# A change to a kernel

A Trainium2 kernel in Tile. Each change is traced through the code before it is run; then its result is given, and at the end why.

## The inputs

The reference program's inputs, by name, type and shape:

~~~text
L0_attn_x: float32 [8, 512, 256]
L0_attn_w_gate: float32 [256, 4]
L0_attn_w_q: float32 [256, 128]
L0_attn_w_k: float32 [4, 256, 128]
L0_attn_w_v: float32 [4, 256, 256]
L0_attn_w_gk1: float32 [4, 256, 16]
L0_attn_w_gk2: float32 [4, 16, 128]
L0_attn_b_gk: float32 [4, 128]
L0_attn_w_ks: float32 [256, 128]
L0_attn_w_vs: float32 [256, 256]
L0_attn_w_gk1s: float32 [256, 16]
L0_attn_w_gk2s: float32 [16, 128]
L0_attn_b_gks: float32 [128]
L0_attn_w_g: float32 [256, 256]
L0_attn_w_o: float32 [256, 256]
L0_attn_norm_w: float32 [64]
L0_ffn_Ws: float32 [256, 8]
L0_ffn_bs: float32 [8]
L0_ffn_W1: float32 [8, 256, 1024]
L0_ffn_b1: float32 [8, 1024]
L0_ffn_W2: float32 [8, 1024, 256]
L0_ffn_b2: float32 [8, 256]
~~~

## The kernel

This version passes the check below. Parts that the changes do not touch are left out, as marked.

~~~python
from contextlib import ExitStack
import concourse.bass as bass
import concourse.tile as tile
from concourse import mybir
from concourse._compat import with_exitstack
F32 = mybir.dt.float32
I32 = mybir.dt.int32
BF16 = mybir.dt.bfloat16
AF = mybir.ActivationFunctionType
ALU = mybir.AluOpType
AX = mybir.AxisListType
P = 128
B, S, D = 8, 512, 256
NC = S // P
# ... lines 15 to 17 left out
H, HK, HV = 4, 32, 64
DK, DV = H * HK, H * HV
M = 4
# ... lines 21 to 27 left out
CH = 64
# ... lines 29 to 35 left out
E, F = 8, 1024
K = N // E
NJ = K // P
NF = F // P
ROW = D + E
# ... lines 41 to 75 left out
def _constants():
# ... lines 77 to 79 left out
    c = {
# ... lines 81 to 95 left out
        "apart": np.tile((np.arange(S) % CH != 0)[None, :], (P, 1)),
# ... lines 97 to 144 left out
):
    nc = tc.nc
    PSUM = bass.MemoryType.PSUM
    out_rows = out.rearrange("b s d -> (b s) d")
# ... lines 149 to 156 left out
    def aux(name):
        return psum["mm"].tile([P, 512], F32, tag="aux", bufs=2, name=name)
    def acc_bank(name):
        return psum["acc"].tile([P, 512], F32, tag="acc", name=name)
    def two_banks(name):
        return psum["mm"].tile([P, 2, 512], F32, tag="pair", bufs=1, name=name)
# ... lines 163 to 165 left out
    keep = cpool.tile([P, CH], I32, name="keep")
# ... lines 167 to 170 left out
    ident, ones = C("ident"), C("ones")
    mhalf = cpool.tile([P, H * NC], F32, name="mhalf")
    nc.gpsimd.memset(mhalf, -0.5)
    rows = dpool.tile([N, ROW], F32, name="rows")
    rows_v = rows.rearrange("(n p) f -> p n f", p=P)
    prob = cpool.tile([P, 2, E, NT // 2], F32, name="prob")
    nc.scalar.preload_act_table_set("natural_log_exp_and_others")
# ... lines 178 to 190 stand in the diff
        return mv, inv_sqrt(pool, mv[:, :, 1], 1.0, n, f"ln_{name}")
    def normalised(src, dst, mv, r):
        for c in range(src.shape[1]):
            nc.vector.tensor_scalar(
                dst[:, c, 0:D], src[:, c, :], mv[:, c, 0:1], r[:, c : c + 1], ALU.subtract, ALU.mult
# ... lines 196 to 198 left out
    def transposed(dst, src, name, bank=aux):
        for k in range(2):
            tp = bank(f"tp_{name}_{k}")
            for c in range(NC):
                nc.tensor.transpose(tp[:, c * P : (c + 1) * P], src[:, c, k * P : (k + 1) * P], ident)
            if k == 0:
                nc.vector.tensor_copy(dst[:, k, :], tp)
            else:
                nc.scalar.copy(dst[:, k, :], tp)
    wp = ctx.enter_context(tc.tile_pool(name="wp", bufs=1))
    wg = wp.tile([P, 2, DV + M], F32, name="wg")
# ... lines 210 to 248 left out
    def gate_and_logits(bp, sp, up, b, xnT):
        gate = bp.tile([P, NC, DV], F32, tag="gate", name=f"gate_{b}")
# ... lines 251 to 264 left out
            ls = up.tile([P, NC // 2 * DV], F32, tag="sq", name=f"ls_{b}_{i}")
# ... lines 266 to 273 left out
    def routing(sp, b, lg):
# ... lines 275 to 282 left out
        ahead = sp.tile([P, NC, M, M], F32, tag="ahead", name=f"ahead_{b}")
        tie = sp.tile([P, NC, M, M], F32, tag="tie", name=f"tie_{b}")
# ... lines 285 to 320 left out
    def head_norms(sp, up, b, halves):
        ms = sp.tile([P, NC, H], F32, tag="ms", name=f"ms_{b}")
        for i in range(NC // 2):
            sq = up.tile([P, 2, DV], F32, tag="sq", name=f"sq_{b}_{i}")
# ... lines 325 to 332 left out
    def projected_out(up, b, xt, halves, gate, ri):
        for i in range(NC // 2):
            og = up.tile([P, 2, DV], F32, tag="og", name=f"og_{b}_{i}")
# ... lines 336 to 342 left out
            tp = aux(f"otp_{b}_{i}")
# ... lines 344 to 348 left out
            ot = up.tile([P, 4 * P], F32, tag="ot", name=f"ot_{b}_{i}")
# ... lines 350 to 363 left out
    def expert_inputs(bp, sp, b, xt):
        xr = bp.tile([P, NC, ROW], F32, tag="xn", name=f"xr_{b}")
# ... lines 366 to 368 left out
        rp = aux(f"rp_{b}")
# ... lines 370 to 378 left out
        re = sp.tile([P, NC, E], F32, tag="re", name=f"re_{b}")
# ... lines 380 to 385 left out
        rm = sp.tile([P, NC], F32, tag="rm", name=f"rm_{b}")
        nc.vector.tensor_reduce(rm, re, AX.X, ALU.max)
        nc.vector.tensor_tensor(re, re, rm.unsqueeze(2).to_broadcast([P, NC, E]), ALU.subtract)
        nc.scalar.activation(re, re, AF.Exp)
        nc.vector.tensor_reduce(rm, re, AX.X, ALU.add)
        nc.vector.reciprocal(rm, rm)
        nc.vector.tensor_tensor(xr[:, :, D:], re, rm.unsqueeze(2).to_broadcast([P, NC, E]), ALU.mult)
        lo = b * NC % (NT // 2)
        nc.vector.tensor_copy(prob[:, b * 2 // B, :, lo : lo + NC].rearrange("p e c -> p c e"), xr[:, :, D:])
        nc.sync.dma_start(out=rows_v[:, b * NC : (b + 1) * NC, :], in_=xr)
    def finish(bp, sp, up, b, xt, halves, gate):
        ri = head_norms(sp, up, b, halves)
        projected_out(up, b, xt, halves, gate, ri)
        expert_inputs(bp, sp, b, xt)
    NG = 1 + M // 2
    far = cpool.tile([P, B * NG * NCH], F32, name="far")
    squares = cpool.tile([P, 2 * NS + 1], F32, name="squares")
    def attention_by_chunks():
        with ExitStack() as actx:
            wc = actx.enter_context(tc.tile_pool(name="wc", bufs=1))
# ... lines 406 to 412 stand in the diff
            load(0)
            load_weights()
            at = wc.tile([P, NCH // 2, H, CH], F32, name="at")
            nc.gpsimd.memset(at, 0.0)
            vbuf = [wc.tile([P, NC, 2, DV], F32, name=f"vals{i}") for i in range(2)]
            for t in vbuf:
                for i in range(2):
                    nc.gpsimd.memset(t[(1 - i) * CH : (2 - i) * CH, :, i, :], 0.0)
# ... lines 421 to 428 stand in the diff
            nc.vector.tensor_scalar(row_of, C("token")[:, :NC], 1.0, None, ALU.add)
            wgk = wc.tile([P, 2, NS, DK], F32, name="wgk")
            def low_rank(m):
                tp = bank(f"w1t_{m}")
                for k in range(2):
                    nc.tensor.transpose(tp[:LOW, k * P : (k + 1) * P], wgk1[:, k, m, :], ident)
                w1t = up.tile([LOW, 2 * P], F32, tag="w1t", name=f"w1t_{m}")
                nc.vector.tensor_copy(w1t, tp[:LOW, : 2 * P])
# ... lines 437 to 446 left out
            def gathered(dst, table, ids):
                nc.gpsimd.indirect_dma_start(
                    out=dst, out_offset=None, in_=table, in_offset=bass.IndirectOffsetOnAxis(ap=ids, axis=0)
                )
            def turned(dst, src, name, pair=True):
                n = src.shape[1]
                both = two_banks(f"tp_{name}") if pair else None
                for k in range(2):
                    tp = both[:, k, :] if pair else aux(f"tp_{name}_{k}")
                    for c in range(n):
                        nc.tensor.transpose(tp[:, c * P : (c + 1) * P], src[:, c, k * P : (k + 1) * P], ident)
                    if not pair:
                        nc.scalar.copy(dst[:, k, :], tp[:, : n * P])
                if pair:
                    nc.scalar.copy(dst, both[:, :, : n * P])
            def a_moments(b):
                state[b]["of_a"] = moments(sp, state[b]["x"], f"a{b}")
            def a_rows(b):
                q = state[b]
                q["xn"] = bp.tile([P, NC, D], F32, tag="xn", name=f"xn_{b}")
                normalised(q["x"], q["xn"], *q["of_a"])
                q["xrows"] = dpool.tile([1 + S, D], F32, name=f"xrows_{b}")
                nc.sync.dma_start(out=q["xrows"][0:1, :], in_=zero)
                nc.sync.dma_start(out=q["xrows"][1:, :].rearrange("(c p) d -> p c d", p=P), in_=q["xn"])
                q["yrows"] = dpool.tile([1 + M * CAP, DV], F32, name=f"yrows_{b}")
                nc.sync.dma_start(out=q["yrows"][0:1, :], in_=zero)
            def a_turned(b, pair=True):
                q = state[b]
                q["xT"] = bp.tile([P, 2, S], F32, tag="xT", bufs=4, name=f"xnT_{b}")
# ... lines 476 to 482 stand in the diff
                        nc.tensor.matmul(
                            gp[:, : DV + M],
                            lhsT=q["xT"][:, k, c * P : (c + 1) * P],
# ... lines 486 to 489 left out
                    nc.scalar.copy(q["gate"][:, c, :], gp[:, : DV + M])
            def silu_log(b, i):
                q = state[b]
                ls = q["ls", i] = up.tile([P, NC // 2, DV], F32, tag="sq", name=f"ls_{b}_{i}")
                nc.scalar.activation(ls, q["gate"][:, 2 * i : 2 * i + 2, :DV], AF.Abs)
                nc.scalar.activation(ls, ls, AF.Exp, scale=-1.0)
                nc.scalar.activation(ls, ls, AF.Ln, bias=1.0)
            def silu_sum(b, i):
                q = state[b]
                ls = q["ls", i]
                nc.vector.scalar_tensor_tensor(ls, q["gate"][:, 2 * i : 2 * i + 2, :DV], 0.0, ls, ALU.min, ALU.subtract)
            def silu_exp(b, i):
                nc.scalar.activation(state[b]["ls", i], state[b]["ls", i], AF.Exp)
            def silu(b, i):
                q = state[b]
                gf = q["gate"][:, 2 * i : 2 * i + 2, :DV]
                nc.vector.tensor_tensor(gf, gf, q["ls", i], ALU.mult)
            def chosen(b):
                q = state[b]
                lg_in = q["gate"][:, :, DV:]
                mx = sp.tile([P, NC], F32, tag="mx", name=f"mx_{b}")
                nc.vector.tensor_reduce(mx, lg_in, AX.X, ALU.max)
                lg = sp.tile([P, NC, M], F32, tag="lg", name=f"lg_{b}")
                nc.vector.tensor_tensor(lg, lg_in, mx.unsqueeze(2).to_broadcast([P, NC, M]), ALU.subtract)
                nc.vector.tensor_scalar(lg, lg, LN_TINY, None, ALU.max)
                q["ex"] = sp.tile([P, NC, M], F32, tag="ex", name=f"ex_{b}")
# ... lines 516 to 523 stand in the diff
                nc.vector.tensor_tensor(
                    tie.rearrange("p c m j -> p c (m j)"), tie.rearrange("p c m j -> p c (m j)"), lower, ALU.mult
                )
                nc.vector.tensor_tensor(ahead, ahead, tie, ALU.add)
                sel = q["sel"] = sp.tile([P, NC, M], F32, tag="sel", name=f"sel_{b}")
                nc.vector.tensor_reduce(sel, ahead, AX.X, ALU.add)
# ... lines 530 to 534 left out
            def counted(b):
                q = state[b]
# ... lines 537 to 616 left out
            def kept_tokens(b, *pairs):
                q = state[b]
                for n in pairs:
                    if n % 2 == 0:
                        q["xc", n // 2] = bp.tile([P, NC, D], F32, tag="xc", name=f"xc_{b}_{n // 2}")
                    src = bp.tile([P, 2], I32, tag="src", bufs=4, name=f"src_{b}_{n}")
# ... lines 623 to 625 left out
            def output_places(b):
                q = state[b]
# ... lines 628 to 631 left out
                nc.vector.tensor_reduce(tot, rw, AX.X, ALU.add)
                nc.vector.reciprocal(tot, tot)
                nc.vector.tensor_tensor(rw, rw, tot.unsqueeze(2).to_broadcast([P, NC, M]), ALU.mult)
                nc.vector.tensor_tensor(rw, rw, kept, ALU.mult)
                at_row = sp.tile([P, NC, M], F32, tag="at_row", name=f"at_row_{b}")
                nc.vector.tensor_tensor(
# ... lines 638 to 649 stand in the diff
                nc.vector.tensor_tensor(at_row, at_row, rw, ALU.mult)
                nc.vector.tensor_reduce(wts[:, 0, :], at_row, AX.X, ALU.add)
                nc.vector.tensor_reduce(wts[:, 1, :], rw, AX.X, ALU.add)
                nc.vector.tensor_tensor(wts[:, 1, :], wts[:, 1, :], wts[:, 0, :], ALU.subtract)
            def outputs_of(b, *tiles):
                q = state[b]
                for c in tiles:
                    y = q["y", c] = bp.tile([P, 2, DV], F32, tag="y", bufs=NC, name=f"y_{b}_{c}")
                    dst = bp.tile([P, 2], I32, tag="dst", bufs=4, name=f"dst_{b}_{c}")
                    nc.vector.tensor_copy(dst, q["two"][:, :, c])
                    for i in range(2):
                        gathered(y[:, i, :], q["yrows"], dst[:, i : i + 1])
            HALVES = range(NC // 2)
            def combined(b, halves=HALVES):
                q = state[b]
                for j in halves:
                    for c in (2 * j, 2 * j + 1):
                        o = q["o"][:, c, :]
                        for i in range(2):
                            nc.vector.scalar_tensor_tensor(
                                o, q["y", c][:, i, :], q["wts"][:, i, c : c + 1], o, ALU.mult, ALU.add
                            )
# ... lines 672 to 677 stand in the diff
                    ms = sp.tile([P, 2 * H], F32, tag="ms", name=f"ms_{b}_{j}")
                    nc.vector.tensor_reduce(ms, q["sq", j].rearrange("p c (h v) -> p (c h) v", h=H), AX.X, ALU.add)
                    q["ri", j] = inv_sqrt(sp, ms, 1.0 / HV, 2 * H, f"o{b}_{j}")
            def o_gated(b, halves=HALVES):
                q = state[b]
                for j in halves:
                    og = q["og", j] = up.tile([P, 2, DV], F32, tag="og", name=f"og_{b}_{j}")
                    nc.vector.tensor_tensor(
                        og.rearrange("p c (h v) -> p (c h) v", h=H),
                        q["o"][:, 2 * j : 2 * j + 2, :].rearrange("p c (h v) -> p (c h) v", h=H),
                        q["ri", j].unsqueeze(2).to_broadcast([P, 2 * H, HV]),
                        ALU.mult,
                    )
# ... lines 691 to 706 stand in the diff
                    yp = q["yp", j] = aux(f"yp_{b}_{j}")
                    for i in range(2):
                        for k in range(2):
                            n = 2 * i + k
                            nc.tensor.matmul(
                                yp[:, i * D : (i + 1) * D],
                                lhsT=q["ot"][:, j, n * P : (n + 1) * P],
# ... lines 714 to 717 left out
            def residual(b, halves=HALVES):
                q = state[b]
# ... lines 720 to 722 left out
                cs = slice(2 * halves[0], 2 * halves[-1] + 2)
                nc.sync.dma_start(out=out[b].rearrange("(c p) d -> p c d", p=P)[:, cs, :], in_=q["x"][:, cs, :])
            def f_moments(b, halves=HALVES):
                for j in halves:
                    state[b]["of_f", j] = moments(sp, state[b]["x"][:, 2 * j : 2 * j + 2, :], f"f{b}_{j}")
            def f_rows(b, halves=HALVES):
                q = state[b]
                if halves[0] == 0:
                    q["xr"] = bp.tile([P, NC, ROW], F32, tag="xn", name=f"xr_{b}")
                for j in halves:
                    cs = slice(2 * j, 2 * j + 2)
                    normalised(q["x"][:, cs, :], q["xr"][:, cs, :], *q["of_f", j])
            def f_turned(b, halves=HALVES):
                q = state[b]
                if halves[0] == 0:
                    q["xrT"] = bp.tile([P, 2, S], F32, tag="xrT", bufs=1, name=f"xrT_{b}")
                cs = slice(2 * halves[0], 2 * halves[-1] + 2)
# ... lines 740 to 746 stand in the diff
                            rp[:, c * E : (c + 1) * E],
                            lhsT=q["xrT"][:, k, c * P : (c + 1) * P],
                            rhs=wsel[:, k, :],
                            start=(k == 0),
                            stop=(k == 1),
                        )
# ... lines 753 to 773 stand in the diff
                lo = b * NC % (NT // 2) + c0
                nc.vector.tensor_copy(prob[:, b * 2 // B, :, lo : lo + n].rearrange("p e c -> p c e"), xr[:, :, D:])
                nc.sync.dma_start(out=rows_v[:, b * NC + c0 : b * NC + c0 + n, :], in_=xr)
# ... lines 777 to 791 stand in the diff
                    for m, ts in [(M, slice(0, S))] if same else self.mems:
                        for k in range(2):
                            nc.tensor.matmul(
                                pp[:, ts], lhsT=w(k, m), rhs=self.xT[:, k, ts], start=(k == 0), stop=(k == 1)
                            )
                    return pp
                def tokens(self):
                    u = self.u
                    if self.gi == 0:
                        return
                    self.xT = bp.tile([P, 2, S], F32, tag="xT", bufs=4, name=f"xcT_{u}")
                    turned(self.xT, state[self.b]["xc", self.gi - 1], f"c{u}", False)
                def gates(self):
                    u = self.u
                    if self.gi == 0:
                        self.xT = state[self.b]["xT"]
                    zp = self.projected(lambda k, m: wgk[:, k, m, :], "zp", False)
                    self.az = az = up.tile([P, S], F32, tag="az", bufs=1, name=f"az_{u}")
                    self.rz = rz = up.tile([P, S], F32, tag="rz", bufs=1, name=f"rz_{u}")
# ... lines 811 to 816 left out
                def values(self):
                    self.vals = vbuf[self.i % 2]
                    for i in range(NC // 2):
# ... lines 820 to 831 left out
                        for j in range(2):
                            js = slice(j * CH, (j + 1) * CH)
                            nc.scalar.copy(
                                self.vals[js, 2 * i : 2 * i + 2, j, :], vp[js, :].rearrange("p (c f) -> p c f", c=2)
                            )
                def decays(self):
                    u, b, gi = self.u, self.b, self.gi
                    gs, rz = self.az, self.rz
                    nc.vector.tensor_tensor(rz, rz, gs, ALU.add)
                    nc.vector.tensor_tensor_scan(gs, C("apart"), rz, 0.0, ALU.mult, ALU.add)
                    g3 = gs.rearrange("p (c t) -> p c t", t=CH)
                    mid = up.tile([P, NCH], F32, tag="mid", name=f"mid_{u}")
                    nc.vector.tensor_copy(mid, g3[:, :, CH // 2 - 1])
                    nc.vector.tensor_tensor(g3, g3, mid.unsqueeze(2).to_broadcast([P, NCH, CH]), ALU.subtract)
                    self.ka = up.tile([P, S], F32, tag="ka", bufs=1, name=f"ka_{u}")
                    nc.scalar.activation(self.ka, gs, AF.Exp, scale=1.0 / GATE_NORM)
                    self.qa = up.tile([P, S], F32, tag="qa", name=f"qa_{u}")
# ... lines 849 to 855 stand in the diff
                    used = NCH // r - 1
                    nc.scalar.activation(
                        self.wm.rearrange("p v (r c) -> p v r c", r=r)[:, :, :, :used],
                        step.rearrange("p (r c) -> p r c", r=r)[:, :, :used].unsqueeze(1).to_broadcast([P, HV, r, used]),
# ... lines 860 to 867 left out
                def heads_apart(self):
                    self.qh = qh = up.tile([P, 2, S], F32, tag="qh", name=f"qh_{self.u}")
                    for i in range(2):
                        nc.scalar.activation(qh[:, i, :], self.qa, AF.Copy, scale=C("odd")[:, i : i + 1])
                def scores(self):
                    u, ka = self.u, self.ka
                    pair = two_banks(f"sc_{u}")
                    sc = [pair[:, g, :].rearrange("p (n h t) -> p n h t", h=2, t=CH) for g in range(2)]
                    half = CH // 2
                    for c in range(NCH):
                        i, p = c % 2, c // 2
                        for r in range(2):
                            lo = c * CH + r * half
                            js = slice(i * CH + r * half, i * CH + (r + 1) * half)
# ... lines 882 to 895 left out
                def turned_keys(self):
                    tp = bank(f"ktp_{self.u}")
# ... lines 898 to 901 left out
                def direct(self):
                    self.op = [acc_bank(f"op_{self.u}_{g}").rearrange("p (n f) -> p n f", f=P) for g in range(2)]
                    for i in range(2):
                        for c in range(NCH):
                            p, js = c // 2, slice(c % 2 * CH, (c % 2 + 1) * CH)
                            for g in range(2):
                                h = 2 * g + i
                                nc.tensor.matmul(
# ... lines 910 to 914 left out
                                    skip_group_check=True,
                                )
                def states(self):
# ... lines 918 to 920 left out
                    for p in range(NC):
                        for h in range(H):
                            hs = slice(h * HK, (h + 1) * HK)
                            nc.tensor.matmul(
                                kvs[hs, 2 * p : 2 * p + 2, :],
                                lhsT=kn[:, p * P + h * HK : p * P + (h + 1) * HK],
                                rhs=vals[:, p, :, h * HV : (h + 1) * HV],
# ... lines 928 to 930 left out
                    us = up.tile([P, HV, NCH], F32, tag="us", bufs=1, name=f"us_{u}")
                    nc.vector.tensor_tensor_scan(
                        us.rearrange("p v c -> p (v c)"),
                        kv,
                        self.wm.rearrange("p v c -> p (v c)"),
# ... lines 936 to 939 left out
                    self.st = up.tile([P, NCH, 2, HV], F32, tag="st", bufs=1, name=f"st_{u}")
                    for i in range(2):
                        nc.scalar.activation(
                            self.st[:, :, i, :], us.rearrange("p v c -> p c v"), AF.Copy, scale=C("odd")[:, i : i + 1]
# ... lines 944 to 949 stand in the diff
                            nc.tensor.matmul(
                                self.op[g][self.half(g, c), c // 2, :],
                                lhsT=self.qa[hs, c * CH : (c + 1) * CH],
                                rhs=self.st[hs, c - 1].rearrange("p i v -> p (i v)"),
                                start=False,
# ... lines 955 to 960 stand in the diff
                        nc.vector.tensor_copy(og[i * CH : (i + 1) * CH, :, P:], self.op[1][self.half(1, i)])
                    if gi == 0:
                        state[b]["o"] = og
                        return
                    nc.sync.dma_start(
                        out=state[b]["yrows"][1 + (gi - 1) * S : 1 + gi * S, :].rearrange("(n p) f -> p n f", p=P), in_=og
                    )
            def weight_square(n):
                w = wq if n == 2 * NS else (wk, wv)[n % 2][:, :, n // 2, :]
                size = 2 * (DV if n % 2 and n < 2 * NS else DK)
# ... lines 971 to 977 stand in the diff
            def put(i, slot, rank, fn, *args):
                slots.setdefault((i, slot), []).append((rank, fn, args))
# ... lines 980 to 995 stand in the diff
                put(i - 2, "A", 1, counted, b)
                put(i - 2, "V", 0, placed, b)
                put(i - 2, "D", 0, who_product, b)
                put(i - 2, "S", 0, own_rows, b)
                put(i - 2, "Y", 0, spread_product, b)
                put(i - 2, "W", 1, kept_rows, b)
                put(i - 2, "W", 1, kept_tokens, b, 0)
                put(i - 2, "W", 6, kept_tokens, b, 1)
                put(i - 1, "V", 3, kept_tokens, b, 2)
                put(i - 1, "W", 0, kept_tokens, b, 3)
                put(i - 2, "W", 5, output_places, b)
                for n in range(2):
                    put(NG * b - 2, "X", 2, silu_log, b, n)
# ... lines 1009 to 1033 stand in the diff
                if i > 0:
                    if n:
                        n.gates()
                    run(i, "A")
# ... lines 1038 to 1040 left out
                    run(i, "V")
                g.scores()
                g.turned_keys()
                if i > 0:
                    run(i, "B")
                    if n:
                        n.decays()
                    run(i, "X")
                g.direct()
                run(i, "D")
                g.states()
                run(i, "S")
# ... lines 1053 to 1093 left out
            a_moments(1)
            a_rows(1)
            output_places(0)
            b1p = bank("b1p")
            nc.tensor.transpose(b1p[:, : E * NF], b1r, ident[: E * NF, : E * NF])
            nc.vector.tensor_copy(b1s, b1p[:, : E * NF])
            for i in range(2):
                silu_log(0, i)
                silu_sum(0, i)
                silu_exp(0, i)
                silu(0, i)
            in_turn(groups[0])
# ... lines 1106 to 1119 stand in the diff
            bp = actx.enter_context(tc.tile_pool(name="bpb", bufs=2))
            sp = actx.enter_context(tc.tile_pool(name="spb", bufs=2))
            up = actx.enter_context(tc.tile_pool(name="upb", bufs=1))
            xp = actx.enter_context(tc.tile_pool(name="xpb", bufs=3))
            xs = {0: load_x(xp, 0)}
# ... lines 1125 to 1130 left out
            more = wb_.tile([P, P + DV], F32, name="more")
# ... lines 1132 to 1136 left out
            at = [wb_.tile([P, H, P], F32, name=f"atb{i}") for i in range(n_at)]
            qbd = [wb_.tile([P, H, S], F32, name=f"qbd{i}") for i in range(n_q)]
            low_t = [wb_.tile([ONE_ROW + 1, S], F32, name=f"low_t{i}") for i in range(2)]
# ... lines 1140 to 1144 left out
            for b in range(B):
# ... lines 1146 to 1152 left out
                gate, lg = gate_and_logits(bp, sp, up, b, xnT)
# ... lines 1154 to 1190 left out
                for m in range(NS):
# ... lines 1192 to 1269 left out
                    tp = bank(f"ktp_{u}")
# ... lines 1271 to 1274 left out
                    state = [None]
# ... lines 1276 to 1286 left out
                    for c in range(NC):
                        cs = slice(c * P, (c + 1) * P)
# ... lines 1289 to 1292 left out
                        for l, size in enumerate(BLOCKS):
                            n, half = P // size, size // 2
# ... lines 1295 to 1304 left out
                        for l, size in enumerate(BLOCKS):
                            n, half = P // size, size // 2
# ... lines 1307 to 1332 left out
                        for h in range(H):
                            nc.tensor.matmul(
# ... lines 1335 to 1339 left out
                                skip_group_check=True,
                            )
                        if c > 0:
                            nc.tensor.matmul(
# ... lines 1344 to 1348 left out
                                skip_group_check=True,
                            )
                finish(bp, sp, up, b, xt, op, gate)
    def experts(way, beside=None):
        with ExitStack() as ectx:
            tk = ectx.enter_context(tc.tile_pool(name=f"tk{way}", bufs=1))
# ... lines 1355 to 1379 left out
            nc.vector.tensor_copy(same, C("same"))
# ... lines 1381 to 1430 left out
            one = ones[:, 0:1].to_broadcast([P, 2 * P])
# ... lines 1432 to 1482 left out
            idx = tk.tile([P, E * NJ], I32, name=f"idx{way}")
# ... lines 1484 to 1486 left out
            def find_tokens(e):
# ... lines 1488 to 1503 left out
                nc.vector.tensor_scalar(num[:, :, 1, :], oa, C("token")[:, 0:1], None, ALU.mult)
                who = found[e] = bank(f"who_{e}{way}")
                for n in range(NT):
                    j = n % 4
                    nc.tensor.matmul(
# ... lines 1509 to 1513 left out
                        skip_group_check=True,
                    )
            def found_tokens(e):
# ... lines 1517 to 1527 left out
                part = fp.tile([P, 2, NJ], F32, tag="part", name=f"part_{e}{way}")
                nc.vector.tensor_reduce(part, pick.rearrange("p k (u i) -> p k i u", u=4), AX.X, ALU.add)
                nc.vector.scalar_tensor_tensor(
                    idx[:, e * NJ : (e + 1) * NJ], part[:, 0, :], float(P), part[:, 1, :], ALU.mult, ALU.add
                )
            def gather(e, behind=None):
                xg = fp.tile([P, NJ, ROW], F32, tag="xg", name=f"xg_{e}{way}")
                for j in range(NJ):
                    i = e * NJ + j
                    ins = nc.gpsimd.indirect_dma_start(
                        out=xg[:, j, :],
                        out_offset=None,
                        in_=rows,
                        in_offset=bass.IndirectOffsetOnAxis(ap=idx[:, i : i + 1], axis=0),
                    ).ins
# ... lines 1543 to 1548 stand in the diff
                for k in range(2):
                    tp = bank(f"tp_e{e}_{k}{way}")
                    for j in range(NJ):
                        nc.tensor.transpose(
                            tp[:, j * P : (j + 1) * P], xgs[e][:, j, k * P : (k + 1) * P], ident
                        )
                    ins = (nc.vector.tensor_copy if k == 0 else nc.scalar.copy)(xgTs[e][:, k, :], tp).ins
                return ins
            digits(slice(0, 1))
# ... lines 1558 to 1560 left out
            digits(slice(1, E))
# ... lines 1562 to 1564 left out
            for e in range(E):
                if e + 2 < E:
                    weights[e + 2] = load_expert(e + 2)
                if e > 0 and e + 1 < E:
# ... lines 1569 to 1581 left out
                if e + 2 < E:
                    find_tokens(e + 2)
                for j in range(NJ):
                    if j == 1 and e + 2 < E:
                        found_tokens(e + 2)
                    if j == 2 and e + 1 < E:
                        turned_tokens(e + 1)
                    yp = aux(f"eyp_{e}_{j}{way}")
                    for f in range(NF):
                        nc.tensor.matmul(
                            yp[:, :D],
                            lhsT=hT[:, f, j * P : (j + 1) * P],
                            rhs=w2[:, f, :],
                            start=(f == 0),
                            stop=(f == NF - 1),
                        )
# ... lines 1598 to 1611 stand in the diff
        nc.vector.tensor_reduce(bad[:, 0:1], far, AX.X, ALU.max)
        nc.vector.tensor_scalar(bad[:, 0:1], bad[:, 0:1], REACH * GATE_NORM, None, ALU.is_gt)
        nc.vector.tensor_reduce(bad[:, 1:2], squares, AX.X, ALU.add)
        n_bad = bank("n_bad")
# ... lines 1616 to 1618 left out
    with ExitStack() as pctx:
        psum_pools(pctx, "", 2)
        attention_by_chunks()
        experts("", first_way_failed)
    n = nc.values_load(bad_i[0:1, 0:1], min_val=0, max_val=P + 1)
    with tc.If(n > 0), ExitStack() as pctx:
        psum_pools(pctx, "_2", 4)
        attention_by_blocks()
        experts("_2")
# ... lines 1628 to 1673 left out
~~~

## The check

Each version is built for the chip and then run in the instruction-level simulator with its race detector on. The run must end, and the outputs must be finite and agree with the reference within bounds. A version can fail by a data race, a semaphore race, a deadlock, NaN or inf, wrong values, a read of memory that it has not written, or a refusal by the build. The simulator fills memory that was never written with NaN and refuses most reads of bytes that still belong to an earlier tile. Tile gives a tile its slot at its first write; tiles of one tag take their slots in the order in which the code first writes them, while other ready work may be reordered; a deadlock over slots is found when the kernel is built. The race detector takes semaphore waits and drains, with what follows from them, as order. Queue order serves between TensorE's matmuls and transposes, except in the row-tile case below; on another engine it does not order a compute instruction's write after an earlier compute instruction's read, whatever the distance. It also counts as data races, when nothing orders them, two engines on one PSUM bank and 32-partition quadrant, reads included; two matmuls from different row tiles of one tiling mode into one bank and quadrant; and two Pool instructions in which different Q7 cores both read or both write the same 16 partitions, the cores being counted from each operand's start partition. A wait on an engine's compute instruction covers its earlier compute instructions. Most reads of SBUF or PSUM bytes last written under another tensor's name are refused, padding included.

## Change 1, to the kernel above

~~~diff
--- before.py
+++ after.py
@@ -178,13 +178,13 @@
     def inv_sqrt(pool, sums, scale, n, name):
         v = pool.tile([P, n], F32, tag="isq_v", name=f"isq_v_{name}")
         nc.vector.tensor_scalar(v, sums, scale, EPS, ALU.mult, ALU.add)
-        r = pool.tile([P, n], F32, tag="isq_r", name=f"isq_r_{name}")
+        r = pool.tile([P, n], F32, tag="isq_r", bufs=4, name=f"isq_r_{name}")
         nc.gpsimd.tensor_tensor(r, v, mhalf[:, :n], ALU.pow)
         return r
     def moments(pool, src, name):
         n = src.shape[1]
         st = pool.tile([P, n, 6], F32, tag="ln_st", name=f"ln_st_{name}")
-        mv = pool.tile([P, n, 2], F32, tag="ln_mv", name=f"ln_mv_{name}")
+        mv = pool.tile([P, n, 2], F32, tag="ln_mv", bufs=4, name=f"ln_mv_{name}")
         for c in range(n):
             nc.vector.bn_stats(st[:, c, :], src[:, c, :])
             nc.vector.bn_aggr(mv[:, c, :], st[:, c, :])
@@ -406,7 +406,7 @@
             bp = actx.enter_context(tc.tile_pool(name="bp", bufs=2))
             sp = actx.enter_context(tc.tile_pool(name="sp", bufs=2))
             up = actx.enter_context(tc.tile_pool(name="up", bufs=2))
-            xp = actx.enter_context(tc.tile_pool(name="xp", bufs=4))
+            xp = actx.enter_context(tc.tile_pool(name="xp", bufs=5))
             state = [{} for _ in range(B)]
             def load(b):
                 state[b]["x"] = load_x(xp, b)
@@ -421,8 +421,7 @@
             wms = [wc.tile([P, HV, NCH], F32, name=f"wm{i}") for i in range(NG)]
             for t in wms:
                 nc.gpsimd.memset(t, 0.0)
-            zero = wc.tile([1, D], F32, name="zero")
-            nc.gpsimd.memset(zero, 0.0)
+            zero = vbuf[0][CH : CH + 1, 0, 0, :]
             nbgk = wc.tile([P, NS], F32, name="nbgk")
             nc.vector.tensor_scalar(nbgk, bgk, -1.0, None, ALU.mult)
             row_of = wc.tile([P, NC], F32, name="row_of")
@@ -476,7 +475,7 @@
                 turned(q["xT"], q["xn"], f"a{b}", pair)
             def gate_products(b):
                 q = state[b]
-                q["gate"] = bp.tile([P, NC, DV + M], F32, tag="gate", bufs=3, name=f"gate_{b}")
+                q["gate"] = bp.tile([P, NC, DV + M], F32, tag="gate", bufs=4, name=f"gate_{b}")
                 for c in range(NC):
                     gp = aux(f"gp_{b}_{c}")
                     for k in range(2):
@@ -516,8 +515,8 @@
                 nc.scalar.activation(q["ex"], lg, AF.Exp)
                 other = lg.unsqueeze(2).to_broadcast([P, NC, M, M])
                 own = lg.unsqueeze(3).to_broadcast([P, NC, M, M])
-                ahead = sp.tile([P, NC, M, M], F32, tag="ahead", name=f"ahead_{b}")
-                tie = sp.tile([P, NC, M, M], F32, tag="tie", name=f"tie_{b}")
+                ahead = sp.tile([P, NC, M, M], F32, tag="ahead", bufs=1, name=f"ahead_{b}")
+                tie = sp.tile([P, NC, M, M], F32, tag="tie", bufs=1, name=f"tie_{b}")
                 nc.vector.tensor_tensor(ahead, other, own, ALU.is_gt)
                 nc.vector.tensor_tensor(tie, other, own, ALU.is_equal)
                 lower = C("lower").unsqueeze(1).to_broadcast([P, NC, M * M])
@@ -638,12 +637,12 @@
                     at_row, kept, C("first_row").unsqueeze(1).to_broadcast([P, NC, M]), ALU.mult
                 )
                 nc.vector.tensor_tensor(at_row, at_row, minus, ALU.subtract)
-                two = sp.tile([P, 2, NC], F32, tag="two", bufs=3, name=f"two_{b}")
+                two = sp.tile([P, 2, NC], F32, tag="two", bufs=4, name=f"two_{b}")
                 nc.vector.tensor_reduce(two[:, 0, :], at_row, AX.X, ALU.max)
                 nc.vector.tensor_reduce(two[:, 1, :], at_row, AX.X, ALU.add)
                 nc.vector.tensor_tensor(two[:, 1, :], two[:, 1, :], two[:, 0, :], ALU.subtract)
                 q["two"] = two
-                wts = q["wts"] = bp.tile([P, 2, NC], F32, tag="wts", name=f"wts_{b}")
+                wts = q["wts"] = bp.tile([P, 2, NC], F32, tag="wts", bufs=3, name=f"wts_{b}")
                 nc.vector.tensor_tensor(
                     at_row, at_row, two[:, 0, :].unsqueeze(2).to_broadcast([P, NC, M]), ALU.is_equal
                 )
@@ -672,6 +671,34 @@
                     sq = q["sq", j] = up.tile([P, 2, DV], F32, tag="sq", name=f"sq_{b}_{j}")
                     half = q["o"][:, 2 * j : 2 * j + 2, :]
                     nc.gpsimd.tensor_tensor(sq, half, half, ALU.mult)
+            def y_sums(b, *tiles):
+                q = state[b]
+                if tiles[0] == 0:
+                    q["ysum"] = bp.tile([P, NC, DV], F32, tag="o_s", name=f"ysum_{b}")
+                for c in tiles:
+                    y = q["y", c]
+                    nc.vector.tensor_scalar(y[:, 0, :], y[:, 0, :], q["wts"][:, 0, c : c + 1], None, ALU.mult)
+                    nc.vector.scalar_tensor_tensor(
+                        q["ysum"][:, c, :], y[:, 1, :], q["wts"][:, 1, c : c + 1], y[:, 0, :], ALU.mult, ALU.add
+                    )
+            def squares_and_gates(b, halves=HALVES):
+                q = state[b]
+                for j in halves:
+                    cs = slice(2 * j, 2 * j + 2)
+                    q["sq", j] = up.tile([P, 2, DV], F32, tag="sq", name=f"sq_{b}_{j}")
+                    q["og", j] = up.tile([P, 2, DV], F32, tag="og", name=f"og_{b}_{j}")
+                    for g in range(2):
+                        fs = slice(g * P, (g + 1) * P)
+                        half = q["op"][g][:, cs, :]
+                        nc.scalar.activation(q["sq", j][:, :, fs], half, AF.Square)
+                        nc.vector.tensor_tensor(q["og", j][:, :, fs], half, q["gate"][:, cs, fs], ALU.mult)
+            def o_scaled(b, halves=HALVES):
+                q = state[b]
+                for j in halves:
+                    og = q["og", j].rearrange("p c (h v) -> p (c h) v", h=H)
+                    nc.vector.tensor_tensor(
+                        og, og, q["ri", j].unsqueeze(2).to_broadcast([P, 2 * H, HV]), ALU.mult
+                    )
             def o_norms(b, halves=HALVES):
                 q = state[b]
                 for j in halves:
@@ -691,16 +718,20 @@
                     nc.vector.tensor_tensor(og, og, q["gate"][:, 2 * j : 2 * j + 2, :DV], ALU.mult)
             def o_turned(b, halves=HALVES):
                 q = state[b]
-                both = two_banks(f"otp_{b}_{halves[0]}")
+                apart = b >= B - 2
                 if halves[0] == 0:
                     q["ot"] = up.tile([P, 2, 4 * P], F32, tag="ot", bufs=1, name=f"ot_{b}")
+                both = None if apart else two_banks(f"otp_{b}")
                 for j in halves:
+                    tp = aux(f"otp_{b}_{j}") if apart else both[:, j, :]
                     for n in range(4):
                         nc.tensor.transpose(
-                            both[:, j, n * P : (n + 1) * P], q["og", j][:, n // 2, n % 2 * P : (n % 2 + 1) * P], ident
+                            tp[:, n * P : (n + 1) * P], q["og", j][:, n // 2, n % 2 * P : (n % 2 + 1) * P], ident
                         )
-                js = slice(halves[0], halves[-1] + 1)
-                nc.scalar.copy(q["ot"][:, js, :], both[:, js, :])
+                    if apart:
+                        nc.scalar.copy(q["ot"][:, j, :], tp)
+                if not apart:
+                    nc.scalar.copy(q["ot"], both)
             def o_projected(b, halves=HALVES):
                 q = state[b]
                 for j in halves:
@@ -740,7 +771,7 @@
                 turned(q["xrT"][:, :, cs.start * P : cs.stop * P], q["xr"][:, cs, :], f"f{b}_{halves[0]}")
             def f_logits(b, halves=HALVES):
                 q = state[b]
-                rp = q["rp"] = aux(f"rp_{b}_{halves[0]}")
+                rp = q["rp", halves[0]] = aux(f"rp_{b}_{halves[0]}")
                 for c in range(2 * halves[0], 2 * halves[-1] + 2):
                     for k in range(2):
                         nc.tensor.matmul(
@@ -753,21 +784,21 @@
             def f_exps(b, halves=HALVES):
                 q = state[b]
                 c0, n = 2 * halves[0], 2 * len(halves)
-                re = q["re"] = sp.tile([P, n, E], F32, tag="re", name=f"re_{b}_{c0}")
+                re = q["re", halves[0]] = sp.tile([P, n, E], F32, tag="re", name=f"re_{b}_{c0}")
                 nc.vector.tensor_tensor(
                     re,
-                    q["rp"][:, c0 * E : (c0 + n) * E].rearrange("p (c e) -> p c e", c=n),
+                    q["rp", halves[0]][:, c0 * E : (c0 + n) * E].rearrange("p (c e) -> p c e", c=n),
                     bsel.unsqueeze(1).to_broadcast([P, n, E]),
                     ALU.add,
                 )
-                rm = q["rm"] = sp.tile([P, n], F32, tag="rm", name=f"rm_{b}_{c0}")
+                rm = q["rm", halves[0]] = sp.tile([P, n], F32, tag="rm", name=f"rm_{b}_{c0}")
                 nc.vector.tensor_reduce(rm, re, AX.X, ALU.max)
                 nc.vector.tensor_tensor(re, re, rm.unsqueeze(2).to_broadcast([P, n, E]), ALU.subtract)
                 nc.scalar.activation(re, re, AF.Exp)
             def f_shares(b, halves=HALVES):
                 q = state[b]
                 c0, n = 2 * halves[0], 2 * len(halves)
-                re, rm, xr = q["re"], q["rm"], q["xr"][:, c0 : c0 + n, :]
+                re, rm, xr = q["re", halves[0]], q["rm", halves[0]], q["xr"][:, c0 : c0 + n, :]
                 nc.vector.tensor_reduce(rm, re, AX.X, ALU.add)
                 nc.vector.reciprocal(rm, rm)
                 nc.vector.tensor_tensor(xr[:, :, D:], re, rm.unsqueeze(2).to_broadcast([P, n, E]), ALU.mult)
@@ -777,15 +808,15 @@
             class Group:
                 def __init__(self, i, b, gi):
                     self.i, self.b, self.gi = i, b, gi
+                    self.sums = gi == 0 and b >= B - 2
                     self.u = f"{b}_{gi}"
                     if gi == 0:
                         self.mems, self.runs = [(M, slice(0, S))], [range(NCH)]
                     else:
                         self.mems = [(2 * gi - 2 + i, slice(i * CAP, (i + 1) * CAP)) for i in range(2)]
                         self.runs = [range(i * NCH // 2, (i + 1) * NCH // 2) for i in range(2)]
-                @staticmethod
-                def half(g, c):
-                    i = c % 2 if g == 0 else 1 - c % 2
+                def half(self, g, c):
+                    i = c % 2 if g == 0 or self.sums else 1 - c % 2
                     return slice(i * CH, (i + 1) * CH)
                 def projected(self, w, name, same):
                     pp = bank(f"{name}_{self.u}")
@@ -849,7 +880,7 @@
                     nc.scalar.activation(self.qa, gs, AF.Exp, scale=-1.0 / GATE_NORM)
                     lo = (b * NG + gi) * NCH
                     nc.vector.tensor_tensor(far[:, lo : lo + NCH], mid, g3[:, :, CH - 1], ALU.max)
-                    self.wm = wms[gi]
+                    self.wm = wms[gi if self.i < n_groups - 1 else 1]
                     step = up.tile([P, NCH], F32, tag="step", name=f"step_{u}")
                     nc.vector.tensor_tensor(step[:, : NCH - 1], g3[:, : NCH - 1, CH - 1], mid[:, 1:], ALU.add)
                     r = len(self.runs)
@@ -944,6 +975,16 @@
                         )
                 def carried(self):
                     u, b, gi = self.u, self.b, self.gi
+                    if self.sums:
+                        for g in range(2):
+                            nc.tensor.matmul(
+                                self.op[g],
+                                lhsT=ident,
+                                rhs=state[b]["ysum"][:, :, g * P : (g + 1) * P],
+                                start=False,
+                                stop=False,
+                                skip_group_check=True,
+                            )
                     for c in (c for run in self.runs for c in run[1:]):
                         for g in range(2):
                             hs = slice(g * P // 2, (g + 1) * P // 2)
@@ -955,6 +996,9 @@
                                 stop=True,
                                 skip_group_check=True,
                             )
+                    if self.sums:
+                        state[b]["op"] = self.op
+                        return
                     og = bp.tile([P, NC, DV], F32, tag="o_s" if gi == 0 else "o_m", name=f"o_{u}")
                     nc.scalar.copy(og[:, :, :P], self.op[0])
                     for i in range(2):
@@ -971,7 +1015,8 @@
                 sq = up.tile([P, 2 * DV], F32, tag="og", name=f"wsq_{n}")
                 sqv = sq[:, :size].rearrange("p (k f) -> p k f", k=2)
                 nc.scalar.activation(sqv, w, AF.Square, accum_out=squares[:, n : n + 1])
-            kinds = [(b, gi) for b in range(B - 1) for gi in range(NG)] + [(B - 1, gi) for gi in (1, 2, 0)]
+            kinds = [(b, gi) for b in range(B - 2) for gi in range(NG)]
+            kinds += [(b, gi) for b in (B - 2, B - 1) for gi in (1, 2)] + [(B - 2, 0), (B - 1, 0)]
             groups = [Group(i, *kind) for i, kind in enumerate(kinds)]
             n_groups = len(groups)
             slots = {}
@@ -980,16 +1025,18 @@
             def run(i, slot):
                 for _, fn, args in sorted(slots.pop((i, slot), []), key=lambda w: w[0]):
                     fn(*args)
+            def at_group(b, gi):
+                return kinds.index((b, gi))
             for g in groups[2:]:
                 put(g.i - 2, "B", 0, g.tokens)
             for n in range(2 * NS + 1):
                 put(n + 1, "X", 9, weight_square, n)
             for b in range(1, B):
-                i = NG * b - (b == B - 1)
+                i = at_group(b, 1) - 1
                 if b > 1:
-                    put(NG * b - 6, "W", 1, load, b)
-                    put(NG * b - 5, "W", 4, a_moments, b)
-                    put(NG * b - 5, "W", 9, a_rows, b)
+                    put(i - 6, "W", 1, load, b)
+                    put(i - 5, "W", 4, a_moments, b)
+                    put(i - 5, "W", 9, a_rows, b)
                 put(i - 3, "A", 0, a_turned, b, b < B - 1)
                 put(i - 3, "B", 1, gate_products, b)
                 put(i - 3, "W", 2, chosen, b)
@@ -1009,25 +1056,41 @@
                     put(NG * b - 2, "W", 7, silu_sum, b, n)
                     put(NG * b - 1, "X", 2, silu_exp, b, n)
                     put(NG * b - 1, "W", 1, silu, b, n)
-            for b in range(B - 1):
-                i = NG * b + 2
+            for b in range(B):
+                i = at_group(b, 2)
                 put(i, "W", 8, outputs_of, b, 0)
                 put(i + 1, "V", 3, outputs_of, b, 1)
                 put(i + 1, "X", 0, outputs_of, b, 2)
                 put(i + 1, "Y", 1, outputs_of, b, 3)
-                put(i + 1, "W", 4, combined, b)
-                put(i + 2, "V", 1, o_norms, b)
-                put(i + 2, "W", 2, o_gated, b)
-                put(i + 3, "A", 1, o_turned, b)
-                put(i + 3, "B", 2, o_projected, b)
-                put(i + 3, "W", 2, residual, b)
-                put(i + 3, "W", 3, f_moments, b)
-                put(i + 4, "W", 0, f_rows, b)
-                put(i + 5, "A", 0, f_turned, b)
-                put(i + 5, "B", 2, f_logits, b)
-                put(i + 5, "W", 0, f_exps, b)
-                put(i + 5, "W", 3, f_shares, b)
-            put(n_groups - 2, "W", 9, outputs_of, B - 1, *range(NC))
+                if b < B - 2:
+                    put(i + 1, "W", 4, combined, b)
+                    put(i + 2, "V", 1, o_norms, b)
+                    put(i + 2, "W", 2, o_gated, b)
+                    put(i + 3, "A", 1, o_turned, b)
+                    put(i + 3, "B", 2, o_projected, b)
+                    put(i + 3, "X" if b == B - 4 else "W", 2, residual, b)
+                    put(i + 3, "W", 3, f_moments, b)
+                    put(i + 4, "W", 0, f_rows, b)
+                    put(i + 5, "A", 0, f_turned, b)
+                    put(i + 5, "B", 2, f_logits, b)
+                    put(i + 5, "W", 0, f_exps, b)
+                    put(i + 5, "W", 3, f_shares, b)
+            b, i = B - 2, at_group(B - 2, 0)
+            put(i - 1, "W", 5, y_sums, b, 0, 1)
+            put(i, "V", 0, y_sums, b, 2, 3)
+            put(i, "W", 1, squares_and_gates, b)
+            put(i, "W", 2, o_norms, b)
+            put(i + 1, "V", 0, y_sums, B - 1, 0, 1)
+            put(i + 1, "B", 0, o_scaled, b)
+            put(i + 1, "D", 0, y_sums, B - 1, 2, 3)
+            put(i + 1, "S", 0, o_turned, b)
+            put(i + 1, "Y", 0, o_projected, b)
+            put(i + 1, "Y", 1, residual, b)
+            put(i + 1, "Y", 2, f_moments, b)
+            for n, work in enumerate((f_rows, f_turned, f_logits, f_exps, f_shares)):
+                put(i + 1, "W", 1 + n, work, b)
+            for n in HALVES:
+                put(i + 1, "W", 0, squares_and_gates, B - 1, range(n, n + 1))
             def in_turn(g):
                 i = g.i
                 n = groups[i + 1] if i + 1 < n_groups else None
@@ -1106,14 +1169,13 @@
             with tc.manual_schedule():
                 for g in groups[1:]:
                     in_turn(g)
-            for i, slot in sorted(slots):
-                run(i, slot)
-            for work in (combined, o_norms, o_gated, o_turned, o_projected, residual, f_moments, f_rows, f_turned):
-                for j in HALVES:
-                    work(B - 1, range(j, j + 1))
-            for j in HALVES:
-                for work in (f_logits, f_exps, f_shares):
-                    work(B - 1, range(j, j + 1))
+                assert not slots
+                for work in (
+                    o_norms, o_scaled, o_turned, o_projected, residual,
+                    f_moments, f_rows, f_turned, f_logits, f_exps, f_shares,
+                ):
+                    for j in HALVES:
+                        work(B - 1, range(j, j + 1))
     def attention_by_blocks():
         with ExitStack() as actx:
             wb_ = actx.enter_context(tc.tile_pool(name="wb", bufs=1))
@@ -1543,6 +1605,22 @@
                     if behind is not None:
                         tc.add_manual_dep(ins, behind.name, mybir.DependencyInfo(mybir.DependencyClass.Sync, mybir.DependencyReason.DATA), reason="not beside the first expert's begin")
                 return xg
+            added = {}
+            def add_to_tokens(e, j, y):
+                i = e * NJ + j
+                ins = nc.gpsimd.indirect_dma_start(
+                    out=out_rows,
+                    out_offset=bass.IndirectOffsetOnAxis(ap=idx[:, i : i + 1], axis=0),
+                    in_=y,
+                    in_offset=None,
+                    compute_op=ALU.add,
+                ).ins
+                for k in range(j):
+                    tc.declare_no_dep(ins, added[e, k], reason="tokens of one expert differ")
+                for k in range(NJ):
+                    if e > 0:
+                        tc.add_manual_dep(ins, added[e - 1, k].name, mybir.DependencyInfo(mybir.DependencyClass.Sync, mybir.DependencyReason.DATA), reason="a token may have both experts")
+                added[e, j] = ins
             xgs, xgTs = {}, {}
             def turned_tokens(e):
                 xgTs[e] = fp.tile([P, 2, K], F32, tag="xgT", name=f"xgT_{e}{way}")
@@ -1598,14 +1676,7 @@
                     y = yo.tile([P, D], F32, tag="y", name=f"y_{e}_{j}{way}")
                     nc.vector.tensor_tensor(y, yp[:, :D], b2s[:, e, :], ALU.add)
                     nc.vector.tensor_scalar(y, y, xg[:, j, D + e : D + e + 1], None, ALU.mult)
-                    i = e * NJ + j
-                    nc.gpsimd.indirect_dma_start(
-                        out=out_rows,
-                        out_offset=bass.IndirectOffsetOnAxis(ap=idx[:, i : i + 1], axis=0),
-                        in_=y,
-                        in_offset=None,
-                        compute_op=ALU.add,
-                    )
+                    add_to_tokens(e, j, y)
     bad = cpool.tile([P, 2], F32, name="bad")
     bad_i = cpool.tile([P, 1], I32, name="bad_i")
     def first_way_failed():
~~~

### Trace

1. The diff, in order.
   - `isq_r` and `ln_mv` go from 2 to 4 slots.
   - `xp` goes from 4 to 5.
   - `zero` becomes a view of `vbuf[0]`.
   - `gate` goes to 4, `ahead` and `tie` to 1, `two` to 4, `wts` to 3.
   - New `y_sums` (tag `o_s`), `squares_and_gates` (tags `sq`, `og`, both acc banks) and `o_scaled`.
   - `o_turned` uses `aux` banks for b >= 6.
   - `rp`, `re` and `rm` are keyed by half.
   - `Group.sums` and `half` change; `wm` of the last group moves; `carried` gets an identity matmul.
   - The group order, the slot table and the tail change.
   - `add_to_tokens` edits dependencies.

2. `zero = vbuf[0][CH : CH + 1, 0, 0, :]`. With i=0 the memset clears partitions 64..127 at index 0, so partition 64, index 0 holds 256 zeros, which is D and also DV. Does `values` overwrite it? It writes `self.vals[js, ..., j, :]`: j=0 touches partitions 0..63 and j=1 touches index 1. The bytes stay zero.

3. Order of groups. b=0..5 fill 0..17; then (6,1)=18, (6,2)=19, (7,1)=20, (7,2)=21, (6,0)=22, (7,0)=23. `at_group(b,1)-1` gives 3b for b<=5, 17 for b=6 and 19 for b=7. For b=7: `gate_products` 16 B, `chosen` 16 W, `counted` 17 A, first `kept_tokens` 17 W1, `tokens` of group 20 at 18 B. Each producer precedes its reader.

4. Slots of `xp`. x_6 is loaded at 11 W1 and can take x_1's slot (last read 9 W0). x_7 is loaded at 13 W1 and takes x_2's (`f_rows` 12 W0). Both are free in time.

5. Tag `xT`, 4 slots. xT_6 (14 A) lives to group 22, xT_7 (16 A) to group 23. At 16 B, `tokens` of 18 comes beside the tile of 17. Is the tile of 16 still held? Scores of 16 need its projections before `run(i, "B")`, and `n.gates()` ran in turn 15. The place of `values` is left out; if it stands before B, four are live. Must a ring reuse xT_6? The old order already held xT_7 over more than four first writes, so free slots are picked, not a ring.

6. Tag `xn`, 2 slots: xr_2 (12 W0, done 13 W3), xn_6 (12 W9, done 14 A), xn_7 (14 W9), xr_3 (15 W0), xr_4 (18), xr_5 (21), xr_6 (23). Each finds a slot whose reads come earlier. `xc`: xc_6_0 15 W, xc_6_1 16 V, xc_7_0 17 W1 (6_0 read 16 B), xc_7_1 18 V (6_1 read 17 B). No circular wait arises.

7. Tags `y` and `wts`. y_7_0 at 21 W8 follows `y_sums` of tiles 0, 1 at 21 W5; y_7_2 at 22 X0 follows 22 V0. wts_6 at 15 W5 meets wts_4, read at 15 W4; wts_7 at 17 W5 has wts_5 and wts_6 beside it: three. gate_7 takes gate_3's slot, last read 13 W2. `two` never has more than three live here.

8. Tags `sq`, `og`, `o_s`. `ls` of b=7 lives from 19 X to 20 W1, after `o_norms(5)` at 19 V1 and before 22 W1. `og` of b=6 lives from 22 W1 to 23 S, and b=7's starts at 23 W0. ysum_6 (21 W5) and ysum_7 (23 V0) follow o_5's last use at 19 W2. By the turns `isq_r` holds at most three tiles, all of moments: in turn 14 two of `f_moments(3)` and one of `a_moments(7)`.

9. `aux`, 2 banks. Turn 17 holds `o_projected(4)` (two banks, B2) and `who_product(7)` (D). Does that jam? The residual of b == B-4 is moved to "X", before D, so the banks are released. In turn 23 `o_turned(6)` copies each bank out before `o_projected` needs both. In the tail, two `rp` tiles are live, read from separate keys; two `re` and two `rm` fit.

10. Is `q["op"]` set before `squares_and_gates` at 22 W1? `outputs_of(b, 0)` sits in the W slot of group (b,2) and gathers the rows that `carried` of that group writes, so W comes after `carried`. The acc banks of group 22 are read at 22 W1, before `direct` of group 23.

11. Layout. For `sums` groups `half` gives c%2 for both g, so op[g] holds token (c//2)*128 + partition, the layout of `ysum`. `direct` covers all 512 columns in both halves, so the written bits are set when the identity matmul with `start=False` adds. The left-out start flags cannot be checked; the swap only relocates quadrants within the bank of g=1.

12. Row tiles. `direct` reaches quadrants c%2 from row tile c%2; `carried` reaches them from row tile g. For g=1, c even, these differ. `self.st` comes from a scan of `kvs`, whose matmuls follow `direct` on TensorE; the wait on it orders the pair. The identity matmul uses all 128 rows, hence another mode than the 64-row tiles, and stands in the queue between them. The Trainium skill's page on TensorE says that matmuls complete in program order.

13. PSUM reads. `nc.scalar.activation(..., half, AF.Square)` and the VectorE multiply read one bank. Two such reads at once would collide, but Tile serialises any same-bank pair of two engines within a tensor. The multiply has one PSUM input and one SBUF input, which is legal. Its gate slice stops at 256 of 260.

14. `wms[... else 1]`. `decays` of 23 comes in turn 22 before `states` of 22 reads wms[0], hence another tile. wms[1] was last read by group 20. With one run, columns 0..6 are written and column 7 keeps its memset zero.

15. `assert not slots`: the largest turn is 23; b=5 ends at 22. All letters used in turn 23 are letters used before. The left-out lines of `in_turn` hide whether Y and W run unconditionally.

16. `add_to_tokens`. Edges between adds of one expert are dropped. Do two of them hit one row? K chosen tokens of one expert are distinct, so the rows are disjoint. Adds of e wait on all four of e-1 by Sync edges, and through them on earlier experts. For e=0, j=1, could the order after the residual DMAs be lost with the edge to (0,0)? Add (0,0) waits for them on the Pool sequencer before it issues, and (0,1) is issued behind it; a semaphore wait there covers it too. That rests on the two keeping code order. Whether the detector resolves actual rows is not printed.

17. Space: `xp` adds 4096 B, `gate` 4160 B; `zero` and the two smaller tags give back about 1.5 KiB. The total cannot be formed.

18. No fault is found. The riskiest access is the pair of concurrent accumulating scatters, closed by the distinct tokens and by `tc.add_manual_dep` over `added[e - 1, k]`; next the identity matmul into `self.op[g]`, closed by TensorE order. The forecast is that the version should pass, with the remaining risk in the race detector or a build refusal for space.

Verdict before the run: it passes the check (chance of passing: 77 in 100).

### Result

The version passed the check.

## Why change 1 passed

A near version deadlocked:

~~~text
DeadlockException: Deadlock detected!
Tile wts_7_5509 (needed by I-5512, InstTensorReduce from kernel.py::650) is waiting for a slot of tag 'wts' of pool 'bp' (bufs=2); all of that tag's slots are held by wts_5_4286, wts_6_4904.
If the tiles on a line above must be live at the same time, raise bufs= for their tag or give some of them another tag.
  line 1741, in kernel: with _tile.TileContext(nc) as tc:
~~~

From that version to this one:

~~~diff
--- before.py
+++ after.py
@@ -638,10 +638,10 @@
                 )
                 nc.vector.tensor_tensor(at_row, at_row, minus, ALU.subtract)
-                two = sp.tile([P, 2, NC], F32, tag="two", bufs=3, name=f"two_{b}")
+                two = sp.tile([P, 2, NC], F32, tag="two", bufs=4, name=f"two_{b}")
                 nc.vector.tensor_reduce(two[:, 0, :], at_row, AX.X, ALU.max)
                 nc.vector.tensor_reduce(two[:, 1, :], at_row, AX.X, ALU.add)
                 nc.vector.tensor_tensor(two[:, 1, :], two[:, 1, :], two[:, 0, :], ALU.subtract)
                 q["two"] = two
-                wts = q["wts"] = bp.tile([P, 2, NC], F32, tag="wts", name=f"wts_{b}")
+                wts = q["wts"] = bp.tile([P, 2, NC], F32, tag="wts", bufs=3, name=f"wts_{b}")
                 nc.vector.tensor_tensor(
                     at_row, at_row, two[:, 0, :].unsqueeze(2).to_broadcast([P, NC, M]), ALU.is_equal
@@ -881,5 +881,5 @@
                     lo = (b * NG + gi) * NCH
                     nc.vector.tensor_tensor(far[:, lo : lo + NCH], mid, g3[:, :, CH - 1], ALU.max)
-                    self.wm = wms[gi]
+                    self.wm = wms[gi if self.i < n_groups - 1 else 1]
                     step = up.tile([P, NCH], F32, tag="step", name=f"step_{u}")
                     nc.vector.tensor_tensor(step[:, : NCH - 1], g3[:, : NCH - 1, CH - 1], mid[:, 1:], ALU.add)
~~~

It could most easily have broken at the slots of tag `wts`. `output_places` is put at `i - 2`, "W", 5, so wts_5 is first written in turn 13, wts_6 in turn 15 and wts_7 in turn 17. `combined(5)` still reads wts_5 at 18 W4, and `y_sums` reads wts_6 as late as 22 V0. Three tiles are therefore live at 17 W5.

In the near version the tag has the pool's two slots. Its message says that wts_7 waits while wts_5 and wts_6 hold both, which is exactly that count. These turns run under `tc.manual_schedule()`, and the read that would free wts_5 stands after the write that waits. The line that differs, `tag="wts", bufs=3`, gives the third slot.

The deciding rule is in the message: tiles of a tag that must be live together need as many slots. The turns come from the code. The old order had no such overlap of three: it wrote wts_7 at 18 W5, just after `combined(5)` at 18 W4. The new one places groups (7, 1) and (7, 2) before group (6, 0), which moves that write to 17 W5.

The same hunk raises `two` to four slots, but by the printed turns no more than three are live (two_5, two_6, two_7).

On a chip. No chip run of this version is shown, and a pass in the simulator leaves that open.

The trace in hindsight. The forecast was right. Step 7 decided it: "wts_7 at 17 W5 has wts_5 and wts_6 beside it: three", the very tiles that the near version's message names.

Step 5 is false in "held xT_7 over more than four first writes": in the old order xT_7 came at 17 A, and only groups 19, 20, 21 and 22 followed before turn 22, so four. Its point against a ring survives.

Steps 5, 11, 12 and 15 leaned on left-out lines; 16 on assumed code order and on an unknown of the detector. The pass settles that the build finds slots and space and that the detector accepts the scatters. Step 18 ranked the scatters riskiest, yet only `wts` has a failing run behind it.

To carry over. When a change reorders work in a manual schedule, list for each tag the turn of first write and of last read of every tile, and compare the greatest overlap with `bufs`, above all for tiles whose first write moved earlier or whose last read moved later.
